# A change to a kernel

A Trainium2 kernel in raw Bass. Each change is traced through the code before it is run; then its result is given, and at the end why.

## The inputs

From the reference program:

~~~python
kernel_name = 'mk_vit_tower_d2_tok_img256_r4_41d4fe'
~~~

The reference program's inputs, by name, type and shape:

~~~text
x: float32 [8, 64, 128, 128]
L0_tok_W_q: float32 [64, 64]
L0_tok_W_k: float32 [64, 64]
L0_tok_W_v: float32 [64, 64]
L0_tok_W_o1: float32 [64, 16]
L0_tok_b_o1: float32 [16]
L0_tok_ln_g: float32 [16]
L0_tok_ln_b: float32 [16]
L0_tok_W_o2: float32 [16, 16]
L0_tok_b_o2: float32 [16]
L0_attn_WQ: float32 [64, 512]
L0_attn_WK: float32 [64, 512]
L0_attn_WV: float32 [64, 512]
L0_attn_Wout: float32 [512, 64]
L0_attn_bout: float32 [64]
L0_ffn_router_w: float32 [8, 64]
L0_ffn_w1: float32 [8, 64, 64]
L0_ffn_b1: float32 [8, 64]
L0_ffn_w2: float32 [8, 64, 64]
L0_ffn_b2: float32 [8, 64]
L1_attn_Wq: float32 [64, 64]
L1_attn_bq: float32 [64]
L1_attn_Wk: float32 [64, 64]
L1_attn_bk: float32 [64]
L1_attn_Wv: float32 [64, 64]
L1_attn_bv: float32 [64]
L1_attn_Wo: float32 [64, 64]
L1_attn_bo: float32 [64]
L1_ffn_ln1_w: float32 [64]
L1_ffn_ln2_w: float32 [64]
L1_ffn_wq: float32 [64, 64]
L1_ffn_wk: float32 [32, 64]
L1_ffn_wv: float32 [32, 64]
L1_ffn_wo: float32 [64, 64]
L1_ffn_router_w: float32 [8, 64]
L1_ffn_w1: float32 [8, 170, 64]
L1_ffn_w2: float32 [8, 64, 170]
L1_ffn_w3: float32 [8, 170, 64]
~~~

## The kernel

This version passes the check below. Parts that the changes do not touch are left out, as marked.

~~~python
from contextlib import ExitStack
import concourse.bass as bass
from concourse import mybir
F32 = mybir.dt.float32
BF16 = mybir.dt.bfloat16
I32 = mybir.dt.int32
U32 = mybir.dt.uint32
ACT = mybir.ActivationFunctionType
ALU = mybir.AluOpType
AX = mybir.AxisListType
P = 128
B = 8
S = 1024
C = 64
T = S // P
NT = B * T
EPS = 1e-5
EPS_RMS = 1e-6
E = 8
HID1 = int(8 / 3 * C)
WD = 128
GRID = 32
OFFSET_SCALE = 4.0
class Scope:
    def __init__(self, nc, ctx, tag):
        self.nc, self.ctx, self.tag = nc, ctx, tag
        self.sems, self.counting, self.held = [], [], ExitStack()
        ctx.push(self.clear)
    def sb(self, name, shape, dt=F32):
        return self.ctx.enter_context(self.nc.sbuf_tensor(f"{self.tag}_{name}", shape, dt))
    def ps(self, name, shape, dt=F32):
        return self.ctx.enter_context(self.nc.psum_tensor(f"{self.tag}_{name}", shape, dt))
    def sem(self, name):
        self.sems.append(self.held.enter_context(self.nc.semaphore(f"{self.tag}_{name}")))
        return self.sems[-1]
# ... lines 36 to 39 left out
                def _(sp):
                    for s in self.sems:
                        sp.sem_clear(s)
        self.held.close()
    def counts(self, names):
        counting = [self.sem(n) for n in names.split()]
        self.counting += counting
        return counting
    def block(self):
        if self.counting:
            with self.nc.Block() as block:
                @block.sync
                def _(sp):
                    for s in self.counting:
                        sp.sem_inc(s, 1)
        return self.ctx.enter_context(self.nc.Block())
def wait(eng, sem, n):
    eng.wait_ge(sem, n + 1)
def need(eng, sem, n):
    if n > 0:
        eng.wait_ge(sem, n)
def split(eng, sem, count, hi, mid, lo, x, rest):
    eng.tensor_copy(hi, x).then_inc(sem, 1)
    eng.wait_ge(sem, count + 1)
    eng.tensor_tensor(rest, x, hi, ALU.subtract).then_inc(sem, 1)
    eng.wait_ge(sem, count + 2)
    eng.tensor_copy(mid, rest).then_inc(sem, 1)
    eng.wait_ge(sem, count + 3)
    eng.tensor_tensor(lo, rest, mid, ALU.subtract).then_inc(sem, 1)
# ... lines 69 to 74 left out
        m.sem(n) for n in ("loaded", "folded", "zeroed", "made_a", "made_w", "made_r", "kept"))
# ... lines 76 to 81 left out
    def _(sp):
        for n, key in enumerate(("q", "k", "v", "o")):
            sp.dma_start(raw[:, n], w[key]).then_inc(loaded, 16)
        if biased:
            for n, key in enumerate(("bq", "bk", "bv")):
                sp.dma_start(bias[:, n:n + 1], w[key]).then_inc(loaded, 16)
    @block.gpsimd
    def _(pool):
        nc.gpsimd.memset(W_aug[:], 0.0).then_inc(zeroed, 1)
        pool.wait_ge(zeroed, 1)
        nc.gpsimd.memset(W_aug[0:1, :, 0, C:C + 1], 1.0).then_inc(zeroed, 1)
        nc.gpsimd.memset(W_aug[C:C + 1, :, 1, C:C + 1], 1.0).then_inc(zeroed, 1)
        pool.wait_ge(zeroed, 3)
# ... lines 95 to 103 left out
        for n, two in ((0, q_two), (2, v_two)):
# ... lines 105 to 139 left out
        ready, loaded = m.sem("ready"), m.sem("loaded")
        step = m.sem("step")
        squared = m.sem("squared")
        rooted = m.sem("rooted")
        block = m.block()
        names = [] if rms else ["sum0", "sum1", "mean0", "mean1", "cen0", "cen1"]
        names += ["ssq0", "ssq1", "rstd0", "rstd1", "out0", "out1"]
        at = {n: k + 1 for k, n in enumerate(names)}
# ... lines 148 to 151 left out
        def _(sp):
            if row is not None:
                src = weight_row if weight_row is not None else bias_row
                sp.dma_start(row[:], src.broadcast_to([P, C])).then_inc(loaded, 16)
# ... lines 156 to 196 left out
        def _(pool):
            nc.gpsimd.memset(eps[:], EPS_RMS if rms else EPS).then_inc(ready, 1)
            if one:
                pool.wait_ge(step, at["out1"])
                nc.gpsimd.memset(out[:, :, 0:1], 1.0).then_inc(ready, 1)
                pool.wait_ge(ready, 2)
def channel_major(nc, tag, ident, V_all, K_all, K_bf):
    with ExitStack() as ctx:
# ... lines 205 to 207 left out
        doubled, turned, kept, cast = (m.sem(n) for n in ("doubled", "turned", "kept", "cast"))
        block = m.block()
        at = lambda b: slice(b * S, (b + 1) * S)
        @block.scalar
        def _(act):
            def double(b):
                need(act, turned, b - 1)
                src = V_all[:, b * T:(b + 1) * T, :].unsqueeze(2).broadcast_to([P, T, 2, C])
# ... lines 216 to 224 left out
        def _(pe):
            for b in range(B):
                need(pe, doubled, b + 1)
                need(pe, kept, b - 1)
                for t in range(T):
                    mm = nc.tensor.transpose(p_t[b % 2][:, t * P:(t + 1) * P],
                                             xt[b % 2][:, t].rearrange("p e c -> p (e c)"), ident[:])
                mm.then_inc(turned, 1)
        @block.vector
        def _(dve):
            for b in range(B):
                need(dve, kept, b + 1)
                nc.vector.tensor_copy(K_bf[:, at(b)], K_all[:, at(b)]).then_inc(cast, 1)
            need(dve, cast, B)
def attention(nc, tag, H, hid, ident, ident_bf, A_all, W_aug, V_all, Q_all, K_all, K_bf, A_row=None, masks=None):
    N = B * H
    HS = S // 2
    causal = masks is not None
    chunks = [(t, e) for t in range(T) for e in range(2) if not causal or e >= t // (T // 2)]
    NC = len(chunks)
    NU = NC // 2
    of_tile = [[c for c, (t, e) in enumerate(chunks) if t == k] for k in range(T)]
    of_unit = [[t for t in range(T) if of_tile[t][-1] // 2 == k] for k in range(NU)]
    RE = 4
# ... lines 249 to 251 left out
    def first_query(c):
        t, e = chunks[c]
        return (t % (T // 2)) * P if causal and e == t // (T // 2) else 0
    def diagonal(c):
        t, e = chunks[c]
        return causal and e == t // (T // 2)
    def keys_seen(t):
        return (t + 1) * P if causal else S
    with ExitStack() as ctx:
# ... lines 261 to 263 left out
        down = m.sb("down", [P, T])
        shift = [m.sb(f"shift{u}", [T, P]) for u in range(2)]
        ex = m.sb("ex", [P, RE, HS])
        z = m.sb("z", [P, HS])
        rden = m.sb("rden", [P, 2, 2, 2])
# ... lines 269 to 272 left out
        p_s = [m.ps(f"p_s{r}", [P, HS]) for r in range(3)]
        p_z = m.ps("p_z", [P, HS])
# ... lines 275 to 294 left out
        block = m.block()
        @block.sync
        def _(sp):
            for i in range(N):
                need(sp, n_kept, i + 1)
                need(sp, q_kept, i + 1)
                for r in range(2):
                    sp.dma_start(q_full[i % 2][r * C:r * C + 1, :], shift[i % 2][:]).then_inc(n_placed, 16)
        @block.tensor
        def _(pe):
# ... lines 305 to 311 left out
            def rows(i, t):
# ... lines 313 to 331 left out
            def turn_shift(i):
                if A_row is None:
                    need(pe, m_taken, T * (i + 1))
                else:
                    need(pe, q_summed, 3 * (i + 1))
                nc.tensor.matmul(p_m[1][0:T, 0:P], down[:], ident[:], start=True, stop=True).then_inc(n_made, 1)
            def score(i, k):
# ... lines 339 to 344 left out
                for r in range(2):
                    c = 2 * k + r
                    t, e = chunks[c]
                    s0 = first_query(c)
                    mm = nc.tensor.matmul(p_s[c % 3][:, s0:HS], K_all[half(r), b * S + t * P:b * S + (t + 1) * P],
                                          q_full[i % 2][half(r), e * HS + s0:(e + 1) * HS], start=True, stop=not diagonal(c))
                for r in range(2):
                    c = 2 * k + r
                    s0 = first_query(c)
# ... lines 354 to 356 left out
            def total(i, t):
# ... lines 358 to 361 left out
                for c in of_tile[t]:
                    e, s0 = chunks[c][1], first_query(c)
# ... lines 364 to 405 left out
        def _(act):
            def cast(i):
                need(act, q_made, i + 1)
                nc.scalar.copy(q_bf[i % 2][:], p_m[0][:]).then_inc(q_cast, 1)
            def keep(i):
                nc.scalar.copy(q_full[i % 2][:], p_m[0][:]).then_inc(q_kept, 1)
            cast(0)
            keep(0)
            for i in range(N):
                for c in range(NC):
                    need(act, s_made, NU * i + c // 2 + 1)
                    need(act, pv_done, NC * i + max(c - RE + 1, 0))
                    s0 = first_query(c)
                    nc.scalar.activation(ex[:, c % RE, s0:HS], p_s[c % 3][:, s0:HS], ACT.Exp).then_inc(exp_done, 1)
# ... lines 420 to 424 left out
        def _(dve):
            def maxima(i, t):
                need(dve, m_made, T * i + t + 1)
                nc.vector.tensor_reduce(down[:, t:t + 1], p_m[(t + 1) % 2][:, 0:keys_seen(t)], AX.X, ALU.max,
                                        negate=True).then_inc(m_taken, 1)
            def constant(i):
                b = i // H
                nc.vector.tensor_tensor(of_row[:], V_all[:, b * T:(b + 1) * T], A_row[:].unsqueeze(1).broadcast_to([P, T, C]),
                                        ALU.mult).then_inc(q_summed, 1)
                need(dve, q_summed, 3 * i + 1)
                nc.vector.tensor_reduce(q_one[:], of_row[:], AX.X, ALU.add).then_inc(q_summed, 1)
            def add_constant(i):
                need(dve, m_taken, T * (i + 1))
                need(dve, q_summed, 3 * i + 2)
                nc.vector.tensor_tensor(down[:], down[:], q_one[:], ALU.add).then_inc(q_summed, 1)
            def keep_shift(i):
                need(dve, n_made, i + 1)
                need(dve, n_placed, 32 * (i - 1))
                nc.vector.tensor_copy(shift[i % 2][:], p_m[1][0:T, 0:P]).then_inc(n_kept, 1)
# ... lines 444 to 451 left out
            def finish(i):
# ... lines 453 to 455 left out
                nc.vector.tensor_copy(z[:], p_z[:]).then_inc(z_kept, 1)
                x = hid[:, b * T:(b + 1) * T, :].rearrange("p (e t) c -> p e t c", e=2)
                for k in range(2):
                    need(dve, y_made, 2 * i + k + 1)
                    p = p_m[1][:, k * HS:k * HS + 4 * (C + 1)].rearrange("p (j e c) -> p e j c", j=2, e=2)
                    nc.vector.reciprocal(rden[:, k], p[:, :, :, C]).then_inc(r_done, 1)
                    need(dve, r_done, 2 * i + k + 1)
                    nc.vector.tensor_tensor(y[:, k], p[:, :, :, 0:C],
                                            rden[:, k].unsqueeze(3).broadcast_to([P, 2, 2, C]),
                                            ALU.mult).then_inc(y_read, 1)
                need(dve, y_read, 2 * i + 2)
                need(dve, h_done, 2 * i)
                for k in range(2):
                    out = x[:, :, 2 * k:2 * k + 2, :]
                    nc.vector.tensor_tensor(out, out, y[:, k], ALU.add).then_inc(h_done, 1)
            queries(0)
            for i in range(N):
                if i + 1 < N:
# ... lines 474 to 480 stand in the diff
        x_p = [m.sb(f"x_p{k}", [P, T, P], BF16) for k in range(2)]
        x_T = [m.sb(f"x_T{k}", [P, S], BF16) for k in range(2)]
        w_raw, w_rest = m.sb("w_raw", [P, P]), m.sb("w_rest", [P, P])
        w_s = m.sb("w_s", [P, 3, P], BF16)
        w_lo = m.sb("w_lo", [P, P], BF16)
# ... lines 486 to 492 stand in the diff
        p_k = m.ps("p_k", [P, S])
        ready, loaded, w_split = m.sem("ready"), m.sem("loaded"), m.sem("w_split")
        (x_split,
         x_turned,
         x_kept,
         projected,
         p_kept,
         v_kept,
         rope_step,
# ... lines 502 to 509 stand in the diff
            for h in range(2):
                sp.dma_start(w_raw[h * C:(h + 1) * C], wqkv).then_inc(loaded, 16)
            sp.dma_start(tab[:], rope).then_inc(loaded, 16)
        @block.gpsimd
        def _(pool):
            nc.gpsimd.memset(q_n[:], 0.0).then_inc(ready, 1)
# ... lines 516 to 529 stand in the diff
                wait(dve, x_turned, b)
                split(nc.vector, x_split, 5 * b + 1, x_p[0][:, :, 0:C], x_p[0][:, :, C:P], x_p[1][:, :, C:P],
                      xn[:, bass.ds(b * T, T), :], rest[:])
                nc.vector.tensor_copy(x_p[1][:, :, 0:C], x_p[0][:, :, 0:C]).then_inc(x_split, 1)
            def by_position(b):
                wait(dve, p_kept, b + 1)
                wait(dve, rope_step, 6 * b)
                of = qkv[:, :, 0:96].rearrange("p t (h d) -> p t h d", d=16)
                cs = lambda k, lo, hi: tab[:, k, :, lo:hi].unsqueeze(2).broadcast_to([P, T, 6, hi - lo])
                tc, ts = (v[:].rearrange("p t (h d) -> p t h d", d=16) for v in (t_cos, t_sin))
                nc.vector.tensor_tensor(tc, of, cs(0, 0, 16), ALU.mult).then_inc(rope_step, 1)
                nc.vector.tensor_tensor(ts[:, :, :, 0:8], of[:, :, :, 8:16], cs(1, 0, 8), ALU.mult).then_inc(rope_step, 1)
# ... lines 542 to 568 stand in the diff
                wait(act, x_turned, b + 1)
                wait(act, projected, b)
                for k in range(2):
                    nc.scalar.copy(x_T[k][:], p_x[k][:]).then_inc(x_kept, 1)
            def keep_projections(b):
                wait(act, projected, b + 1)
                wait(act, rope_step, 6 * b)
# ... lines 576 to 588 stand in the diff
                keep_k(b)
                keep_x(b + 1)
                keep_q(b)
                keep_projections(b + 1)
            keep_k(B - 1)
            keep_q(B - 1)
            wait(act, q_kept, B)
            wait(act, v_kept, B)
        @block.tensor
        def _(pe):
            def turn_x(b):
                wait(pe, x_split, 5 * b + 5)
                wait(pe, x_kept, 2 * b)
                for k in range(2):
                    for t in range(T):
                        mm = nc.tensor.transpose(p_x[k][:, t * P:(t + 1) * P], x_p[k][:, t, :], ident_bf[:])
                mm.then_inc(x_turned, 1)
            def project(b):
                wait(pe, x_kept, 2 * b + 2)
                wait(pe, p_kept, b)
                for t in range(T):
                    for q in range(3):
                        mm = nc.tensor.matmul(p_p[:, t, :], x_T[q // 2][:, t * P:(t + 1) * P], w_s[:, q],
                                              start=(q == 0), stop=(q == 2))
                mm.then_inc(projected, 1)
            def turn_qk(b):
                wait(pe, rope_step, 6 * b + 6)
# ... lines 616 to 625 stand in the diff
                turn_qk(b)
# ... lines 627 to 632 stand in the diff
    with ExitStack() as ctx:
        m = Scope(nc, ctx, tag + "s")
        patch = [m.sb(f"patch{u}", [P, T, 4, C]) for u in range(2)]
        f_ref = m.sb("f_ref", [P, T, 4])
        ref = m.sb("ref", [P, T, 2])
        half = m.sb("half", [P, T, 2, C])
        feat, rest = m.sb("feat", [P, T, C]), m.sb("rest", [P, T, C])
        x_p = [m.sb(f"x_p{k}", [P, T, P], BF16) for k in range(2)]
        x_T = [m.sb(f"x_T{k}", [P, S], BF16) for k in range(2)]
        w_raw, w_rest = m.sb("w_raw", [P, N]), m.sb("w_rest", [P, N])
        w_s, w_lo = m.sb("w_s", [P, 3, N], BF16), m.sb("w_lo", [P, N], BF16)
        o_raw, o_rest, o_sum = m.sb("o_raw", [P, G]), m.sb("o_rest", [P, G]), m.sb("o_sum", [P, 3, G])
        o_p = m.sb("o_p", [P, 3, G], BF16)
        o_s = m.sb("o_s", [P, G], BF16)
        o_rows = m.sb("o_rows", [P, 3])
        rows = m.sb("rows", [P, 4, G])
# ... lines 649 to 661 left out
        ready, loaded, split_w, split_o = (m.sem(n) for n in ("ready", "loaded", "split_w", "split_o"))
        patch_in = [m.sem(f"patch_in{u}") for u in range(2)]
        step = m.sem("step")
# ... lines 665 to 673 left out
        block = m.block()
# ... lines 675 to 679 left out
        at = {n: k + 1 for k, n in enumerate(names)}
        @block.sync
        def _(sp):
# ... lines 683 to 687 left out
            sp.wait_ge(ready, 1)
            for dst, src in loads:
                sp.dma_start(dst, src).then_inc(loaded, 16)
            with sp.Fori(0, B // 2) as g:
                for u in range(2):
                    wait(sp, patch_read[u], g)
                    src = d["patches"][bass.ds((2 * g + u) * S, S), :].rearrange("(t p) c -> p t c", p=P)
                    sp.dma_start(patch[u][:].rearrange("p t k c -> p t (k c)"), src).then_inc(patch_in[u], 16)
        @block.gpsimd
        def _(pool):
            nc.gpsimd.memset(o_raw[:], 0.0).then_inc(ready, 1)
            nc.gpsimd.memset(eps[:], EPS).then_inc(ready, 1)
            nc.gpsimd.memset(h_p[:], 0.0).then_inc(ready, 1)
            nc.gpsimd.iota(base[:], pattern=[[(WD - 1) * WD, B], [0, T], [0, 8]], base=0, channel_multiplier=0,
                           allow_small_or_imprecise_dtypes=True).then_inc(ready, 1)
        @block.vector
        def _(dve):
            dve.wait_ge(ready, 1)
# ... lines 706 to 813 left out
        def _(pe):
# ... lines 815 to 831 left out
            def turn(g, u):
                wait(pe, h_kept[u], g)
                for t in range(T):
                    mm = nc.tensor.transpose(p_h[u][:, t * P:(t + 1) * P],
                                             h_p[:, bass.ds((2 * g + u) * T + t, 1), :].rearrange("p a c -> p (a c)"),
                                             ident_bf[:])
                mm.then_inc(h_turned[u], 1)
# ... lines 839 to 854 left out
def sampled_attention(nc, tag, d, ident, Q_tok, I_all, F_all, hid, fetched, A_all, W_aug, bias_row, fold):
    H = T
    N = B * H
    HS = S // 2
    NC = 2 * T
    R = len(fetched)
    NP = 8
    RE = 4
    LEAD = 12
    AHEAD = 13
    half_of = lambda r: slice(r * C, (r + 1) * C)
    with ExitStack() as ctx:
# ... lines 867 to 870 left out
        K_bf = m.sb("K_bf", [P, 2, S], BF16)
# ... lines 872 to 878 left out
        down = [m.sb(f"down{u}", [P, T]) for u in range(2)]
        shift = [m.sb(f"shift{u}", [T, P]) for u in range(2)]
        ex = m.sb("ex", [P, RE, HS])
        z = m.sb("z", [P, HS])
        rden = m.sb("rden", [P, 2, 2, 2])
# ... lines 884 to 894 left out
        p_q = m.ps("p_q", [P, S])
        p_s = [m.ps(f"p_s{r}", [P, HS]) for r in range(3)]
        p_z = m.ps("p_z", [P, HS])
# ... lines 898 to 923 left out
         ) = (m.sem(n) for n in ("ready", "ln", "squared", "rooted", "doubled", "k_turned", "k_kept", "k_cast"))
# ... lines 925 to 943 left out
        block = m.block()
# ... lines 945 to 1004 left out
            def turn_shift(i):
                need(pe, m_taken, T * (i + 1))
                nc.tensor.matmul(p_q[0:T, HS:HS + P], down[i % 2][:], ident[:], start=True, stop=True).then_inc(n_made, 1)
# ... lines 1008 to 1130 left out
            def raise_scores(u):
                need(act, s_made, u + 1)
                need(act, pv_done, 2 * u - 2)
                for c in (2 * u, 2 * u + 1):
                    nc.scalar.activation(ex[:, c % RE], p_s[c % 3][:], ACT.Exp).then_inc(exp_done, 1)
# ... lines 1136 to 1257 left out
            def maxima(n):
                i, t = divmod(n, T)
                need(dve, m_made, n + 1)
                if t == 0:
                    need(dve, n_made, i - 1)
                reduce(down[i % 2][:, t:t + 1], p_m[:], AX.X, ALU.max, negate=True).then_inc(m_taken, 1)
            def keep_shift(i):
                need(dve, n_made, i + 1)
                need(dve, n_placed, 32 * (i - 1))
                nc.vector.tensor_copy(shift[i % 2][:], p_q[0:T, HS:HS + P]).then_inc(n_kept, 1)
            def keep_totals(i):
                need(dve, pv_done, NC * (i + 1))
                need(dve, y_made, 2 * i)
                nc.vector.tensor_copy(z[:], p_z[:]).then_inc(z_kept, 1)
            def divide(i, r):
                need(dve, y_made, 2 * i + r + 1)
                p = p_q[:, r * HS:r * HS + 4 * (C + 1)].rearrange("p (j e c) -> p e j c", j=2, e=2)
                nc.vector.reciprocal(rden[:, r], p[:, :, :, C]).then_inc(r_done, 1)
                need(dve, r_done, 2 * i + r + 1)
                tt(y[:, r], p[:, :, :, 0:C], rden[:, r].unsqueeze(3).broadcast_to([P, 2, 2, C]),
                   ALU.mult).then_inc(y_read, 1)
# ... lines 1279 to 1393 left out
        w_raw = m.sb("w_raw", [P, E])
        w_rest = m.sb("w_rest", [P, E])
        w_s = m.sb("w_s", [P, 3, E], BF16)
        w_lo = m.sb("w_lo", [P, E], BF16)
        logits, ex, prob, others, eq, named, gate, g_rest = (m.sb(n, [P, NT, E]) for n in (
            "logits", "ex", "prob", "others", "eq", "named", "gate", "g_rest"))
# ... lines 1400 to 1416 left out
        ready, loaded, w_split = m.sem("ready"), m.sem("loaded"), m.sem("w_split")
        step = m.sem("step")
        raised = m.sem("raised")
        joined = m.sem("joined")
        block = m.block()
        @block.sync
        def _(sp):
            for h in range(2):
                sp.dma_start(w_raw[h * C:(h + 1) * C], router).then_inc(loaded, 16)
# ... lines 1426 to 1437 left out
        at = {n: k + 1 for k, n in enumerate(names)}
# ... lines 1439 to 1520 left out
            def turn(g, u):
                wait(pe, x_split, 5 * (2 * g + u) + 5)
                wait(pe, kept[u], 2 * g)
                for k, x in enumerate((x_hm[u], x_hl[u])):
                    for t in range(T):
                        mm = nc.tensor.transpose(p_t[u][:, k, t * P:(t + 1) * P], x[:, t, :], ident_bf[:])
                mm.then_inc(turned[u], 1)
# ... lines 1528 to 1556 left out
def experts(nc, tag, kind, hid, ident, w, X_all, G_all):
    gelu = kind == "gelu"
    hidden = w["w2"].shape[0]
    NK = (hidden + P - 1) // P
# ... lines 1561 to 1568 left out
    with ExitStack() as ctx:
        m = Scope(nc, ctx, tag + "e")
        NW = 1 if gelu else 2
        w_raw = m.sb("w_raw", [P, NK * P])
        w_rest = m.sb("w_rest", [P, NK * P])
        w_lo = m.sb("w_lo", [P, NK * P], BF16)
        w_in = [[m.sb(f"w_in{n}{k}", [P, NK * P], BF16) for k in range(3)] for n in range(NW)]
        w2 = m.sb("w2", [P, NK, C])
        two = m.sb("two", [P, C])
# ... lines 1578 to 1603 left out
        loaded, loaded3, zeroed, w_split, b_split = (m.sem(n) for n in
                                                     ("loaded", "loaded3", "zeroed", "w_split", "b_split"))
        block = m.block()
# ... lines 1607 to 1625 left out
        def _(pool):
            for x in zeroing:
                nc.gpsimd.memset(x[:], 0.0).then_inc(zeroed, 1)
        @block.tensor
        def _(pe):
# ... lines 1631 to 1659 left out
            def turn(n):
                wait(pe, y_kept, n + 1)
                wait(pe, added, n)
                for j in range(J):
                    mm = nc.tensor.matmul(p_o[:, j, :], yT[:, j * P:(j + 1) * P], two[:], start=True, stop=True)
                mm.then_inc(turned, 1)
# ... lines 1666 to 1726 left out
            def add(n):
                wait(dve, turned, n + 1)
                x = hid[:, bass.ds(n * J, J), :]
                nc.vector.tensor_tensor(x, x, p_o[:], ALU.add).then_inc(added, 1)
# ... lines 1731 to 1752 left out
def build(nc, ins, out, stages):
    with ExitStack() as ctx:
        g = Scope(nc, ctx, "g")
        hid = g.sb("hid", [P, NT, C])
        ident = g.sb("ident", [P, P])
        ident_bf = g.sb("ident_bf", [P, P], BF16)
# ... lines 1759 to 1761 left out
        with nc.Block() as block:
            @block.gpsimd
            def _(pool):
                nc.gpsimd.memset(ident[:], 0.0).then_inc(made, 1)
# ... lines 1766 to 1769 left out
                nc.gpsimd.tensor_copy(ident_bf[:], ident[:]).then_inc(made, 1)
                pool.wait_ge(made, 3)
            @block.sync
            def _(sp):
                if "h" in ins:
                    sp.dma_start(hid[:], ins["h"].rearrange("(t p) c -> p t c", p=P)).then_inc(loaded, 16)
                    sp.wait_ge(loaded, 16)
# ... lines 1777 to 1784 left out
        def attn_layer(k):
            tag, H, _, _, bias_row = layers[k]
            A_all, W_aug, A_row = made[k]
# ... lines 1788 to 1792 left out
            with ExitStack() as sub:
                m = Scope(nc, sub, tag)
                V_all = m.sb("V_all", [P, NT, C])
                K_all = m.sb("K_all", [P, B * S])
                K_bf = m.sb("K_bf", [P, B * S], BF16)
# ... lines 1798 to 1808 left out
        if folded:
            with ExitStack() as sub:
                m = Scope(nc, sub, "tk")
                Q_all = m.sb("Q_all", [P, NT, C])
# ... lines 1813 to 1817 left out
        def moe_layer(tag, kinds, hid, router, norm_row, w):
            with ExitStack() as sub:
# ... lines 1820 to 1822 left out
                with ExitStack() as inner:
                    xn = Scope(nc, inner, tag + "i").sb("xn", [P, NT, C])
                    normalise(nc, tag + "v", hid, xn, rms=kinds[0] == "rms", weight_row=norm_row)
                    gates(nc, tag, kinds[0], hid, xn, ident_bf, router, X_all, G_all)
                experts(nc, tag, kinds[1], hid, ident, w, X_all, G_all)
# ... lines 1828 to 1831 left out
        if "attn1" in stages:
            attn_layer(1)
        xs = g.sb("xs", [P, NT, C])
        last = "moe1" in stages or "gqa" in stages
        if last:
            normalise(nc, "n1", hid, xs)
# ... lines 1838 to 1886 stand in the diff
        with nc.Block() as block:
            @block.sync
            def _(sp):
                if last:
                    sp.wait_ge(summed, 1)
                sp.dma_start(out.rearrange("(t p) c -> p t c", p=P), hid[:] if not last or "attn0" in stages else xs[:]).then_inc(stored, 16)
                sp.wait_ge(stored, 16)
            @block.vector
            def _(dve):
                if last:
                    nc.vector.tensor_tensor(hid[:], hid[:], xs[:], ALU.add).then_inc(summed, 1)
def host_layout(v, np):
    ins = {}
    if "x" in v:
# ... lines 1901 to 1903 left out
        at = (line + np.float32(1)) * np.float32(0.5) * np.float32(WD - 1)
# ... lines 1905 to 1918 left out
        ins["o_rows"] = (np.array([0, 0, 0, 1, 1, 2, 3, 3]).repeat(16)[:, None] == np.arange(3)).astype(np.float32)
# ... lines 1920 to 1924 left out
    for n in "qkv":
        ins[f"W{n}1"] = v[f"L1_attn_W{n}"].reshape(C, 1, C)
        ins[f"b{n}1"] = v[f"L1_attn_b{n}"].reshape(C, 1)
    ins["Wo1T"] = v["L1_attn_Wo"].T.reshape(C, 1, C)
    ins["bo1"] = v["L1_attn_bo"].reshape(1, C)
    of_expert = lambda n: (np.arange(E)[:, None] == np.arange(E * n)[None, :] // n).astype(np.float32)
    ins["router0"] = v["L0_ffn_router_w"].T
    ins["w1_0"] = v["L0_ffn_w1"].transpose(1, 0, 2).reshape(C, E * C)
    ins["w2_0"] = v["L0_ffn_w2"].reshape(E * C, C)
# ... lines 1934 to 1944 stand in the diff
                     np.sin(np.concatenate([angle, angle], -1)) * np.repeat(np.float32([-1, 1]), 8)])
    ins["rope"] = rope.astype(np.float32).reshape(2, T, P, 16).transpose(2, 0, 1, 3)
    ins["wqkv"] = np.concatenate([v["L1_ffn_wq"], v["L1_ffn_wk"], v["L1_ffn_wv"]]).T
    ins["woT"] = v["L1_ffn_wo"].T
    ins["ln1"] = v["L1_ffn_ln1_w"].reshape(1, C)
    ins["router1"] = v["L1_ffn_router_w"].T
# ... lines 1951 to 1956 left out
def kernel(**inputs):
    import numpy as np
# ... lines 1959 to 1961 left out
    ins = host_layout(v, np)
# ... lines 1963 to 1966 left out
    for name, a in ins.items():
        arrays[name] = np.ascontiguousarray(a)
        aps[name] = nc.dram_tensor(name, arrays[name].shape, mybir.dt.from_np(arrays[name].dtype),
                                   kind="ExternalInput").ap()
# ... lines 1971 to 1975 left out
~~~

## The check

Each version is built for the chip and then run in the instruction-level simulator with its race detector on. The run must end, and the outputs must be finite and agree with the reference within bounds. A version can fail by a data race, a semaphore race, a deadlock, NaN or inf, wrong values, a read of memory that it has not written, or a refusal by the build. The simulator fills memory that was never written with NaN and refuses most reads of bytes that still belong to an earlier tile. The race detector takes semaphore waits and drains, with what follows from them, as order. Queue order serves between TensorE's matmuls and transposes, except in the row-tile case below; on another engine it does not order a compute instruction's write after an earlier compute instruction's read, whatever the distance. It also counts as data races, when nothing orders them, two engines on one PSUM bank and 32-partition quadrant, reads included; two matmuls from different row tiles of one tiling mode into one bank and quadrant; and two Pool instructions in which different Q7 cores both read or both write the same 16 partitions, the cores being counted from each operand's start partition. A wait on an engine's compute instruction covers its earlier compute instructions. Most reads of SBUF or PSUM bytes last written under another tensor's name are refused, padding included.

## Change 1, to the kernel above

~~~diff
--- before.py
+++ after.py
@@ -474,7 +474,7 @@
                     queries(i + 1)
                 finish(i)
             need(dve, h_done, 2 * N)
-def rotary_heads(nc, tag, xn, ident, ident_bf, wqkv, rope, V_all, Q_all, K_all, K_bf):
+def rotary_heads(nc, tag, xn, ident, ident_bf, wqkv, rope, V_all, Q_all, Q_bf, K_all, K_bf):
     with ExitStack() as ctx:
         m = Scope(nc, ctx, tag + "r")
         rest = m.sb("rest", [P, T, C])
@@ -486,7 +486,7 @@
         tab = m.sb("tab", [P, 2, T, 16])
         qkv = m.sb("qkv", [P, T, P])
         t_cos, t_sin = m.sb("t_cos", [P, T, 96]), m.sb("t_sin", [P, T, 96])
-        q_n, k_n = m.sb("q_n", [P, T, P]), m.sb("k_n", [P, T, P])
+        q_n, k_n = m.sb("q_n", [P, T, 4, 32]), m.sb("k_n", [P, T, 4, 32])
         p_x = [m.ps(f"p_x{k}", [P, S], BF16) for k in range(2)]
         p_p = m.ps("p_p", [P, T, P])
         p_q = m.ps("p_q", [P, S])
@@ -502,8 +502,8 @@
          qk_turned,
          q_kept,
          k_kept,
-         k_cast,
-         ) = m.counts("x_split x_turned x_kept projected p_kept v_kept rope_step qk_turned q_kept k_kept k_cast")
+         cast,
+         ) = m.counts("x_split x_turned x_kept projected p_kept v_kept rope_step qk_turned q_kept k_kept cast")
         block = m.block()
         @block.sync
         def _(sp):
@@ -516,14 +516,15 @@
             nc.gpsimd.memset(k_n[:], 0.0).then_inc(ready, 1)
             nc.gpsimd.memset(V_all[:], 0.0).then_inc(ready, 1)
             pool.wait_ge(ready, 3)
-            for e in range(2):
-                nc.gpsimd.memset(k_n[:, :, e * C:e * C + 1], 1.0).then_inc(ready, 1)
-            nc.gpsimd.memset(V_all[:, :, 0:1], 1.0).then_inc(ready, 1)
+            nc.gpsimd.memset(k_n[:, :, :, 0:1], 1.0).then_inc(ready, 1)
+            nc.gpsimd.memset(V_all[:, :, :, 0:1], 1.0).then_inc(ready, 1)
         @block.vector
         def _(dve):
             dve.wait_ge(loaded, 48)
-            split(nc.vector, w_split, 0, w_s[:, 0], w_s[:, 1], w_lo[:], w_raw[:], w_rest[:])
-            dve.wait_ge(w_split, 4)
+            nc.vector.tensor_scalar(w_raw[:, 0:C], w_raw[:, 0:C], 0.25, None, ALU.mult).then_inc(w_split, 1)
+            dve.wait_ge(w_split, 1)
+            split(nc.vector, w_split, 1, w_s[:, 0], w_s[:, 1], w_lo[:], w_raw[:], w_rest[:])
+            dve.wait_ge(w_split, 5)
             nc.vector.tensor_copy(w_s[0:C, 2], w_lo[0:C]).then_inc(w_split, 1)
             nc.vector.tensor_copy(w_s[C:P, 2], w_s[C:P, 0]).then_inc(w_split, 1)
             def split_x(b):
@@ -542,27 +543,27 @@
                 nc.vector.tensor_tensor(ts[:, :, :, 8:16], of[:, :, :, 0:8], cs(1, 8, 16), ALU.mult).then_inc(rope_step, 1)
                 wait(dve, rope_step, 6 * b + 3)
                 wait(dve, qk_turned, b)
-                both = lambda v: v[:, :, 0:C].unsqueeze(2).broadcast_to([P, T, 2, C])
-                nc.vector.tensor_tensor(q_n[:].rearrange("p t (e c) -> p t e c", e=2), both(t_cos), both(t_sin),
-                                        ALU.add).then_inc(rope_step, 1)
+                four = lambda v: v[:, :, 0:C].rearrange("p t (h d) -> p t h d", h=4)
+                nc.vector.tensor_tensor(q_n[:, :, :, 1:17], four(t_cos), four(t_sin), ALU.add).then_inc(rope_step, 1)
                 two = lambda v: v[:, :, C:96].rearrange("p t (g d) -> p t g d", g=2)
                 for e in range(2):
-                    nc.vector.tensor_tensor(
-                        k_n[:, :, e * C:(e + 1) * C].rearrange("p t (g d) -> p t g d", g=2)[:, :, :, 1:17],
-                        two(t_cos), two(t_sin), ALU.add).then_inc(rope_step, 1)
+                    nc.vector.tensor_tensor(k_n[:, :, e:4:2, 1:17], two(t_cos), two(t_sin),
+                                            ALU.add).then_inc(rope_step, 1)
             def parts(b):
                 wait(dve, k_kept, b + 1)
                 at = bass.ds(b * S, S)
-                nc.vector.tensor_copy(K_bf[:, at], K_all[:, at]).then_inc(k_cast, 1)
+                nc.vector.tensor_copy(K_bf[:, at], K_all[:, at]).then_inc(cast, 1)
+                wait(dve, q_kept, b + 1)
+                nc.vector.tensor_copy(Q_bf[:, at], Q_all[:, at]).then_inc(cast, 1)
             split_x(0)
-            dve.wait_ge(ready, 6)
+            dve.wait_ge(ready, 5)
             with dve.Fori(0, B - 1) as b:
                 by_position(b)
                 split_x(b + 1)
                 parts(b)
             by_position(B - 1)
             parts(B - 1)
-            wait(dve, k_cast, B)
+            wait(dve, cast, 2 * B)
         @block.scalar
         def _(act):
             def keep_x(b):
@@ -576,13 +577,14 @@
                 wait(act, v_kept, b)
                 nc.scalar.copy(qkv[:], p_p[:]).then_inc(p_kept, 1)
                 wait(act, p_kept, b + 1)
-                nc.scalar.copy(V_all[:, bass.ds(b * T, T), 1:33], qkv[:, :, 96:P]).then_inc(v_kept, 1)
+                nc.scalar.copy(V_all[:, bass.ds(b * T, T), :, 1:17],
+                               qkv[:, :, 96:P].rearrange("p t (g d) -> p t g d", g=2)).then_inc(v_kept, 1)
             def keep_k(b):
                 wait(act, qk_turned, b + 1)
                 nc.scalar.copy(K_all[:, bass.ds(b * S, S)], p_k[:]).then_inc(k_kept, 1)
             def keep_q(b):
                 nc.scalar.copy(Q_all[:, bass.ds(b * S, S)], p_q[:]).then_inc(q_kept, 1)
-            act.wait_ge(ready, 6)
+            act.wait_ge(ready, 5)
             keep_x(0)
             keep_projections(0)
             with act.Fori(0, B - 1) as b:
@@ -616,10 +618,10 @@
                 wait(pe, q_kept, b)
                 wait(pe, k_kept, b)
                 for t in range(T):
-                    nc.tensor.transpose(p_k[:, t * P:(t + 1) * P], k_n[:, t, :], ident[:])
-                    mm = nc.tensor.transpose(p_q[:, t * P:(t + 1) * P], q_n[:, t, :], ident[:])
+                    nc.tensor.transpose(p_k[:, t * P:(t + 1) * P], k_n[:, t].rearrange("p h d -> p (h d)"), ident[:])
+                    mm = nc.tensor.transpose(p_q[:, t * P:(t + 1) * P], q_n[:, t].rearrange("p h d -> p (h d)"), ident[:])
                 mm.then_inc(qk_turned, 1)
-            pe.wait_ge(w_split, 6)
+            pe.wait_ge(w_split, 7)
             turn_x(0)
             project(0)
             with pe.Fori(0, B - 1) as b:
@@ -627,6 +629,248 @@
                 turn_x(b + 1)
                 project(b + 1)
             turn_qk(B - 1)
+def grouped_attention(nc, tag, xs, ident, ident_bf, w_o, V_all, Q_all, Q_bf, K_all, K_bf, masks):
+    NH, HD, G = 4, 16, 32
+    HS = S // 2
+    units = [(t, e) for e in range(2) for t in range(T) if e >= t // (T // 2)]
+    NU = len(units)
+    rows_of = [(t, e) for t in range(T) for e in range(t // (T // 2) + 1)]
+    AHEAD = NU + 3
+    NR = 3
+    grp = lambda h: slice(h * G, (h + 1) * G)
+    def first_query(t, e):
+        return (t % (T // 2)) * P if e == t // (T // 2) else 0
+    def diagonal(t, e):
+        return e == t // (T // 2)
+    def keys_seen(t, e):
+        return min((t + 1) * P - e * HS, HS)
+    with ExitStack() as ctx:
+        m = Scope(nc, ctx, tag + "a")
+        down = [m.sb(f"down{u}", [P, NH, T]) for u in range(2)]
+        later = m.sb("later", [P, NH, T // 2])
+        shift = [m.sb(f"shift{u}", [NH * T, P]) for u in range(2)]
+        ex = m.sb("ex", [P, 2, NH, HS])
+        z = m.sb("z", [P, 2, HS])
+        rden = m.sb("rden", [P, T // 2, NH])
+        y = m.sb("y", [P, T // 2, NH, HD])
+        y_T = m.sb("y_T", [NH * HD, HS])
+        p_s = m.ps("p_s", [P, NH, HS])
+        p_r = [m.ps(f"p_r{r}", [P, HS]) for r in range(NR)]
+        p_z = m.ps("p_z", [P, HS])
+        (s_made,
+         exp_done,
+         pv_done,
+         z_kept,
+         r_made,
+         r_taken,
+         joined,
+         n_placed,
+         inverted,
+         ) = (m.sem(n) for n in ("s_made", "exp_done", "pv_done", "z_kept", "r_made", "r_taken", "joined", "n_placed",
+                                 "inverted"))
+        block = m.block()
+        use = {}
+        def number(*key):
+            use[key] = len(use)
+        def number_step(n):
+            b, u = divmod(n, NU)
+            if n + AHEAD < B * NU:
+                for h in range(NH):
+                    number("rows", n + AHEAD, h)
+            if n >= 0:
+                for k, kind in enumerate(("z", "y", "out")):
+                    if u == 1 + k and b > 0:
+                        number(kind, b - 1, 1)
+                    if u == 5 + k:
+                        number(kind, b, 0)
+            if u == 9 and 0 <= b + 1 < B:
+                number("shift", b + 1)
+        for n in range(-AHEAD, B * NU):
+            number_step(n)
+        for kind in ("z", "y", "out"):
+            number(kind, B - 1, 1)
+        @block.sync
+        def _(sp):
+            for b in range(B):
+                need(sp, r_taken, use["shift", b] + 1)
+                for h in range(NH):
+                    sp.dma_start(Q_all[h * G:h * G + 1, b * S:(b + 1) * S], shift[b % 2][h * T:(h + 1) * T, :]).then_inc(n_placed, 16)
+        @block.tensor
+        def _(pe):
+            def bank(*key):
+                need(pe, r_taken, use[key] - NR + 1)
+                return p_r[use[key] % NR]
+            def rows(n, h):
+                b, k = divmod(n, NU)
+                t, e = rows_of[k]
+                w = keys_seen(t, e)
+                out = bank("rows", n, h)
+                mm = nc.tensor.matmul(out[:, 0:w], Q_bf[grp(h), b * S + t * P:b * S + (t + 1) * P],
+                                      K_bf[grp(h), b * S + e * HS:b * S + e * HS + w], start=True, stop=not diagonal(t, e))
+                if diagonal(t, e):
+                    mm = nc.tensor.matmul(out[:, w - P:w], ident_bf[:], masks[0], start=False, stop=True)
+                mm.then_inc(r_made, 1)
+            def turn_shift(b):
+                out = bank("shift", b)
+                need(pe, joined, b + 1)
+                nc.tensor.matmul(out[0:NH * T, 0:P], down[b % 2][:].rearrange("p h t -> p (h t)"), ident[:],
+                                 start=True, stop=True).then_inc(r_made, 1)
+            def turn_z(b, e):
+                out = bank("z", b, e)
+                need(pe, z_kept, 2 * b + e + 1)
+                for j in range(T // 2):
+                    mm = nc.tensor.transpose(out[:, j * P:(j + 1) * P], z[:, e, j * P:(j + 1) * P], ident[:])
+                mm.then_inc(r_made, 1)
+            def turn_y(b, e):
+                out = bank("y", b, e)
+                need(pe, r_taken, use["z", b, e] + 1)
+                for j in range(T // 2):
+                    mm = nc.tensor.transpose(out[0:NH * HD, j * P:(j + 1) * P], y[:, j].rearrange("p h d -> p (h d)"), ident[:])
+                mm.then_inc(r_made, 1)
+            def project_out(b, e):
+                out = bank("out", b, e)
+                need(pe, r_taken, use["y", b, e] + 1)
+                for j in range(T // 2):
+                    mm = nc.tensor.matmul(out[:, j * C:(j + 1) * C], y_T[:, j * P:(j + 1) * P], w_o[:], start=True, stop=True)
+                mm.then_inc(r_made, 1)
+            def score(n):
+                b, u = divmod(n, NU)
+                t, e = units[u]
+                s0 = first_query(t, e)
+                if u == 0:
+                    need(pe, n_placed, 64 * (b + 1))
+                for h in range(NH):
+                    if h % 2 == 0:
+                        need(pe, exp_done, 2 * n - 1 + h // 2)
+                    mm = nc.tensor.matmul(p_s[:, h, s0:HS], K_all[grp(h), b * S + t * P:b * S + (t + 1) * P],
+                                          Q_all[grp(h), b * S + e * HS + s0:b * S + (e + 1) * HS],
+                                          start=True, stop=not diagonal(t, e))
+                    if h % 2 == 1 and not diagonal(t, e):
+                        mm.then_inc(s_made, 1)
+                if diagonal(t, e):
+                    for h in range(NH):
+                        mm = nc.tensor.matmul(p_s[:, h, s0:s0 + P], ident_bf[:], masks[1], start=False, stop=True)
+                        if h % 2 == 1:
+                            mm.then_inc(s_made, 1)
+            def total(n):
+                b, u = divmod(n, NU)
+                t, e = units[u]
+                s0 = first_query(t, e)
+                need(pe, exp_done, 2 * n + 2)
+                if t == 0:
+                    need(pe, z_kept, 2 * b + e)
+                for h in range(NH):
+                    nc.tensor.matmul(p_z[grp(h), s0:HS], V_all[:, b * T + t, h // 2, :], ex[:, n % 2, h, s0:HS],
+                                     start=(t == 0), stop=(t == max(k for k, f in units if f == e))).then_inc(pv_done, 1)
+            def step(n):
+                b, u = divmod(n, NU)
+                if n + 1 < B * NU:
+                    score(n + 1)
+                ahead = n + AHEAD < B * NU
+                for h in range(2):
+                    if ahead:
+                        rows(n + AHEAD, h)
+                total(n)
+                for h in range(2, NH):
+                    if ahead:
+                        rows(n + AHEAD, h)
+                for k, turn in enumerate((turn_z, turn_y, project_out)):
+                    if u == 1 + k and b > 0:
+                        turn(b - 1, 1)
+                    if u == 5 + k:
+                        turn(b, 0)
+                if u == 9 and b + 1 < B:
+                    turn_shift(b + 1)
+            for n in range(-AHEAD, 0):
+                for h in range(NH):
+                    rows(n + AHEAD, h)
+                if n % NU == 9 and n >= -NU:
+                    turn_shift(n // NU + 1)
+            score(0)
+            for n in range(B * NU):
+                step(n)
+            turn_z(B - 1, 1)
+            turn_y(B - 1, 1)
+            project_out(B - 1, 1)
+        @block.scalar
+        def _(act):
+            def raise_scores(n):
+                t, e = units[n % NU]
+                s0 = first_query(t, e)
+                need(act, pv_done, NH * (n - 1))
+                for k in range(2):
+                    need(act, s_made, 2 * n + k + 1)
+                    nc.scalar.activation(ex[:, n % 2, 2 * k:2 * k + 2, s0:HS], p_s[:, 2 * k:2 * k + 2, s0:HS],
+                                         ACT.Exp).then_inc(exp_done, 1)
+            def keep_totals(b, e):
+                need(act, pv_done, NH * (b * NU + (T // 2 if e == 0 else NU)))
+                if b > 0:
+                    need(act, r_made, use["z", b - 1, e] + 1)
+                nc.scalar.copy(z[:, e], p_z[:]).then_inc(z_kept, 1)
+            raise_scores(0)
+            for n in range(B * NU):
+                if n + 1 < B * NU:
+                    raise_scores(n + 1)
+                if n % NU == T // 2 - 1:
+                    keep_totals(n // NU, 0)
+                if n % NU == NU - 1:
+                    keep_totals(n // NU, 1)
+        @block.vector
+        def _(dve):
+            tt, reduce = nc.vector.tensor_tensor, nc.vector.tensor_reduce
+            def bank(*key):
+                need(dve, r_made, use[key] + 1)
+                return p_r[use[key] % NR]
+            def maxima(n, h):
+                b, k = divmod(n, NU)
+                t, e = rows_of[k]
+                if k == 0 and h == 0 and b >= 2:
+                    need(dve, r_made, use["shift", b - 2] + 1)
+                src = bank("rows", n, h)
+                dst = down[b % 2][:, h, t:t + 1] if e == 0 else later[:, h, t - T // 2:t - T // 2 + 1]
+                reduce(dst, src[:, 0:keys_seen(t, e)], AX.X, ALU.max, negate=True).then_inc(r_taken, 1)
+            def join(b):
+                need(dve, r_taken, use["rows", (b + 1) * NU - 1, NH - 1] + 1)
+                late = down[b % 2][:, :, T // 2:T]
+                tt(late, late, later[:], ALU.min).then_inc(joined, 1)
+            def keep_shift(b):
+                src = bank("shift", b)
+                need(dve, n_placed, 64 * (b - 1))
+                nc.vector.tensor_copy(shift[b % 2][:], src[0:NH * T, 0:P]).then_inc(r_taken, 1)
+            def divide(b, e):
+                src = bank("z", b, e)[:].rearrange("p (j h c) -> p j h c", h=NH, c=G)
+                nc.vector.reciprocal(rden[:], src[:, :, :, 0]).then_inc(inverted, 1)
+                need(dve, inverted, 2 * b + e + 1)
+                tt(y[:], src[:, :, :, 1:HD + 1], rden[:].unsqueeze(3).broadcast_to([P, T // 2, NH, HD]),
+                   ALU.mult).then_inc(r_taken, 1)
+            def keep_y(b, e):
+                src = bank("y", b, e)
+                nc.vector.tensor_copy(y_T[:], src[0:NH * HD, :]).then_inc(r_taken, 1)
+            def add(b, e):
+                src = bank("out", b, e)
+                x = xs[:, b * T + e * (T // 2):b * T + (e + 1) * (T // 2), :]
+                tt(x, x, src[:, 0:(T // 2) * C].rearrange("p (j c) -> p j c", c=C), ALU.add).then_inc(r_taken, 1)
+            def step(n):
+                b, u = divmod(n, NU)
+                if n + AHEAD < B * NU:
+                    for h in range(NH):
+                        maxima(n + AHEAD, h)
+                if n >= 0:
+                    for k, take in enumerate((divide, keep_y, add)):
+                        if u == 1 + k and b > 0:
+                            take(b - 1, 1)
+                        if u == 5 + k:
+                            take(b, 0)
+                if u == 8 and 0 <= b + 1 < B:
+                    join(b + 1)
+                if u == 9 and 0 <= b + 1 < B:
+                    keep_shift(b + 1)
+            for n in range(-AHEAD, B * NU):
+                step(n)
+            divide(B - 1, 1)
+            keep_y(B - 1, 1)
+            add(B - 1, 1)
+            need(dve, r_taken, len(use))
 def sampling_points(nc, tag, d, ident_bf, Q_all, I_all, F_all):
     G = 16
     N = C + G
@@ -1838,49 +2082,37 @@
         if "gqa" in stages:
             with ExitStack() as sub:
                 m = Scope(nc, sub, "q1")
-                A_all = m.sb("A_all", [P, 4, 2, C])
-                W_aug = m.sb("W_aug", [P, 4, 2, C + 1])
-                V_all = m.sb("V_all", [P, NT, C])
+                V_all = m.sb("V_all", [P, NT, 2, 32])
                 Q_all = m.sb("Q_all", [P, B * S])
+                Q_bf = m.sb("Q_bf", [P, B * S], BF16)
                 K_all = m.sb("K_all", [P, B * S])
                 K_bf = m.sb("K_bf", [P, B * S], BF16)
                 masks = m.sb("masks", [P, 2, P], BF16)
                 masks_32 = m.sb("masks_32", [P, 2, P])
+                w_o = m.sb("w_o", [C, C])
                 w_loaded, w_ready = m.sem("w_loaded"), m.sem("w_ready")
                 with nc.Block() as block:
                     @block.gpsimd
                     def _(pool):
-                        nc.gpsimd.memset(W_aug[:], 0.0).then_inc(w_ready, 1)
                         nc.gpsimd.memset(masks_32[:], 0.0).then_inc(w_ready, 1)
-                        pool.wait_ge(w_ready, 2)
+                        pool.wait_ge(w_ready, 1)
                         for k, sign in enumerate((1, -1)):
                             nc.gpsimd.affine_select(out=masks_32[:, k], in_=masks_32[:, k], compare_op=ALU.is_ge,
                                                     fill=-1e30, base=0, pattern=[[-sign, P]],
                                                     channel_multiplier=sign).then_inc(w_ready, 1)
+                        pool.wait_ge(w_ready, 3)
+                        nc.gpsimd.tensor_copy(masks[:], masks_32[:]).then_inc(w_ready, 1)
                         pool.wait_ge(w_ready, 4)
-                        nc.gpsimd.tensor_copy(masks[:], masks_32[:]).then_inc(w_ready, 1)
-                        pool.wait_ge(w_ready, 5)
-                        nc.gpsimd.memset(W_aug[0:1, :, 0, C:C + 1], 1.0).then_inc(w_ready, 1)
-                        pool.wait_ge(w_ready, 6)
-                        nc.gpsimd.memset(W_aug[C:C + 1, :, 1, C:C + 1], 1.0).then_inc(w_ready, 1)
-                        pool.wait_ge(w_ready, 7)
                     @block.sync
                     def _(sp):
-                        for r in range(2):
-                            for e in range(2):
-                                sp.dma_start(A_all[r * C:(r + 1) * C, :, e], ins["pick"]).then_inc(w_loaded, 16)
-                        sp.wait_ge(w_ready, 7)
-                        for h in range(4):
-                            for e in range(2):
-                                o = e * C + 1 + 16 * (h // 2)
-                                sp.dma_start(W_aug[o:o + 16, h, e, 0:C], ins["woT"][h * 16:(h + 1) * 16]).then_inc(w_loaded, 16)
-                        sp.wait_ge(w_loaded, 16 * 12)
+                        sp.dma_start(w_o[:], ins["woT"]).then_inc(w_loaded, 16)
+                        sp.wait_ge(w_loaded, 16)
                 with ExitStack() as inner:
                     xn = Scope(nc, inner, "q1i").sb("xn", [P, NT, C])
                     normalise(nc, "q1v", xs, xn, rms=True, weight_row=ins["ln1"])
-                    rotary_heads(nc, "q1", xn, ident, ident_bf, ins["wqkv"], ins["rope"], V_all, Q_all, K_all, K_bf)
-                attention(nc, "q1", 4, xs, ident, ident_bf, A_all, W_aug, V_all, Q_all, K_all, K_bf,
-                          masks=(masks[:, 0], masks[:, 1]))
+                    rotary_heads(nc, "q1", xn, ident, ident_bf, ins["wqkv"], ins["rope"], V_all, Q_all, Q_bf, K_all, K_bf)
+                grouped_attention(nc, "q1", xs, ident, ident_bf, w_o, V_all, Q_all, Q_bf, K_all, K_bf,
+                                  (masks[:, 0], masks[:, 1]))
         if "moe1" in stages:
             moe_layer("m1", ("rms", "silu"), xs, ins["router1"], ins["ln2"],
                       {"w1": ins["w1_1"], "w3": ins["w3_1"], "w2": ins["w2_1"], "spread": ins["spread1"]})
@@ -1934,11 +2166,6 @@
     ins["b1_0"] = v["L0_ffn_b1"].reshape(E * C // P, P).T
     ins["b2_0"] = v["L0_ffn_b2"]
     ins["spread0"] = of_expert(C)
-    pick = np.zeros((C, 4, C), np.float32)
-    for h in range(4):
-        for d in range(16):
-            pick[16 * h + d, h, 1 + 32 * (h // 2) + d] = 0.25
-    ins["pick"] = pick
     freq = 1.0 / 10000.0 ** (np.arange(0, 16, 2, dtype=np.float32) / 16)
     angle = np.outer(np.arange(S, dtype=np.float32), freq)
     rope = np.stack([np.cos(np.concatenate([angle, angle], -1)),
~~~

### Trace

1. Hunks in order.
 - `rotary_heads` takes `Q_bf`. `q_n`, `k_n` become `[P, T, 4, 32]`, and `k_cast` becomes `cast`.
 - Pool memsets: ones go to slot 0 of each 32-group of `k_n` and `V_all`; `ready` totals 5.
 - DVE scales `w_raw[:, 0:C]` by 0.25; `w_split` totals 7.
 - `by_position`, V copy and transposes are re-indexed, and `parts` gains a `q_kept` wait and the `Q_bf` copy.
 - New `grouped_attention`: PSUM `p_s`, `p_r`, `p_z`; nine semaphores; numbering `use`.
 - The caller drops `A_all`, `W_aug` and `pick`, and adds `Q_bf` and `w_o`; `w_ready` totals 4.

2. `w_split`: the scale gives 1, and `wait_ge(w_split, 1)` orders the in-place result before `split(..., 1, ...)`, whose waits are 2, 3, 4. The fourth part gives 5, which is awaited. Two copies give 7, and PE waits 7. `loaded` is 48 for three DMAs. Rotation is linear, so 0.25 on the q columns replaces the 0.25 of `pick`. Closed.

3. `ready`: three memsets, a Pool wait of 3, then two more give 5. DVE and ACT both wait 5. Slots 17..31 stay zero from the memset, since DVE and ACT write only `1:17`.

4. Head mapping. `k_n[:, :, e:4:2]` with e=0 fills heads 0, 2 with groups 0, 1; e=1 fills heads 1, 3. Heads 0, 1 thus use group 0, matching `V_all[..., h // 2, :]`. `rope_step` counts 3+1+2 = 6 per batch, as its waits expect.

5. Does the new `wait(dve, q_kept, b + 1)` in `parts` close a cycle? ACT reaches `keep_q(b)` after `keep_x(b + 1)`, which needs PE `turn_x(b + 1)`, which needs `split_x(b + 1)`. DVE runs `split_x(b + 1)` before `parts(b)`. For b=7, `keep_q(B - 1)` follows `keep_k` alone. No cycle. `cast` rises by 2 per batch, and the last wait is 2B above its initial 1.

6. Caller block: memset 1, selects 3, copy 4, each awaited. `w_o` is `[64, 64]`, one DMA, wait 16. `masks[0]` keeps p − j ≥ 0 (query partition), and `masks[1]` keeps j − p ≥ 0 (key partition). Both match their uses.

7. Sizes. `units`: e=0 gives 4, e=1 gives 8, so NU=12 and AHEAD=15. `rows_of` is 4 + 8 = 12, also matching. PSUM is 4 + 3 + 1 = 8 banks. SBUF grows by 16 KiB for `Q_bf` less about 4 KiB. The printed tensors during `rotary_heads` come to about 194 KiB against 208 KiB usable; left-out globals prevent an exact sum. Grouped attention itself needs about 25 KiB with `xn` gone, which is lower.

8. Does PE bank order equal `use` order? Step n on PE: rows h=0,1, then 2,3; z at u=1/5, y at 2/6, out at 3/7; shift at u=9. `number_step` is the same. In the prologue, n=-15 has b=-2, so 0 <= -1 fails; PE has `n >= -NU`. At n=-3 both number shift 0. The last z, y, out (7,1) agree. DVE has the same order, and each take increments `r_taken` once (`divide` only on its multiply).

9. Bank reuse: use k waits `r_taken >= k-2`, so use k-3 is taken before its bank is rewritten. DVE reads after `r_made >= k+1`. No collision on `p_r`.

10. Shift chain. First trip: `join(0)` at n=-4 follows maxima(11) and waits its `r_taken`; PE `turn_shift(0)` at n=-3 waits `joined` 1; `keep_shift(0)` waits `r_made`; SP issues four DMAs, each `[8, 128]` into a 1024-wide row h*32; `score(0)` waits 64. Middle, b=3: `turn_shift(3)` in step 33, `score(36)` in step 35. SP cannot issue batch 3 before `r_taken` of shift 3, by which time PE passed the 192 wait at `score(24)`; DMA counts do not mix. `keep_shift(b)` waits 64*(b-1) before overwriting `shift[b % 2]`.

11. Can a DVE write overtake an earlier DVE read of `later`? Queue order does not count here. Batch b+1's first `later` write is its k=5. Between stands `keep_shift(b)`, whose `r_made` wait implies PE saw `joined` b+1, so the read ended. For `down`, maxima(k=0) waits shift b-2. For `rden`, `y`, `y_T`, the awaited new bank use follows earlier PE instructions that themselves waited on the old take. All ordered.

12. Score pipe. Unit n writes banks 0,1 after `exp_done` 2n-1 and banks 2,3 after 2n; ACT reads pairs after `s_made` 2n+1 and 2n+2. Diagonal units put the increments on the mask matmuls of h=1 and h=3, so ACT on banks 0,1 meets PE only on 2,3. Each 32-row tile owns its bank; the mask has K=128, another tiling mode, over the same rows. Its `start=False` lands on columns whose bits are set.

13. Is row or column position 96 legal? The Trainium skill's TensorE page allows tile positions 0/32/64/96 and measures 16 tiles, so `grp(3)` stands.

14. Totals. `p_z[grp(h)]` uses the full K; four heads share the bank but sit in four quadrants. The skill's PSUM page makes the `first_mm` clear per quadrant written, so t=0 of head 1 leaves head 0 alone. At t=0, s0=0 for both e, so every column is started. `ex[n % 2]` is rewritten after `pv_done` 4(n-1), which covers total(n-2).

15. Cycle at the totals? At step 16, total(16) waits `z_kept` 3. ACT reaches `keep_totals(1, 0)` at its n=15, after `raise_scores(16)`, whose scores PE made in step 15, and after `pv_done` 64 from total(15). It also waits `r_made` of z(0,0), made in step 5. At step 24, total(24) waits 4 from ACT n=23, likewise earlier. The end: z(7,1) waits 16 keeps, all produced. No cycle.

16. Output. z transposed gives `(j h c)` = 4·4·32; slot 0 is the denominator, `1:17` the values. `y` becomes 64 rows, and `y_T.T @ w_o` is y times `wo` transposed. Four `start=True` matmuls fill disjoint columns and never accumulate. `x` covers tiles b*8 + 4e to +4. Row maxima: t≥4 takes the min of negated halves, and `keys_seen(4, 1)` is 128.

17. Forecast: no fault was found. The riskiest new access is `later` being rewritten after `join`, closed by `need(pe, joined, b + 1)` through `keep_shift`'s bank wait. The residual doubts are the unformed SBUF total and the mixed-height matmuls in one bank. A pass is expected.

Verdict before the run: it passes the check (chance of passing: 83 in 100).

### Result

The version passed the check. It also gave the right result on a Trainium2 chip.

## Why change 1 passed

A near version read memory that it had not written, or went out of bounds:

~~~text
RuntimeError: Attempt to read data for sbuf tensor q1a_down1 (id: 227) accessed memory that's potentially conflicting with
  - q1i_xn (line 30, 
~~~

From that version to this one:

~~~diff
--- before.py
+++ after.py
@@ -684,5 +684,5 @@
                     if u == 5 + k:
                         number(kind, b, 0)
-            if u == 9 and b + 1 < B:
+            if u == 9 and 0 <= b + 1 < B:
                 number("shift", b + 1)
         for n in range(-AHEAD, B * NU):
@@ -785,5 +785,5 @@
                 for h in range(NH):
                     rows(n + AHEAD, h)
-                if n % NU == 9:
+                if n % NU == 9 and n >= -NU:
                     turn_shift(n // NU + 1)
             score(0)
@@ -862,7 +862,7 @@
                         if u == 5 + k:
                             take(b, 0)
-                if u == 8 and b + 1 < B:
+                if u == 8 and 0 <= b + 1 < B:
                     join(b + 1)
-                if u == 9 and b + 1 < B:
+                if u == 9 and 0 <= b + 1 < B:
                     keep_shift(b + 1)
             for n in range(-AHEAD, B * NU):
~~~

The easiest place to break is the lookahead prologue of `grouped_attention`. With NU = 12 and AHEAD = 15, `for n in range(-AHEAD, B * NU)` starts at n = -15, and `divmod(-15, 12)` gives b = -2, u = 9. There `if u == 9 and b + 1 < B` alone is true, because b + 1 = -1. The near version therefore numbered a shift for batch -1, and its tensor queue, guarded only by `if n % NU == 9:`, ran `turn_shift(-1)`. Its `need(pe, joined, 0)` emits no wait, and `-1 % 2` picks `down[1]`, whose first maxima belong to batch 1. The matmul thus read bytes last written as `q1i_xn`, exactly the pair in the message `q1a_down1` / `q1i_xn`.

This version writes `0 <= b + 1 < B` in the numbering and before `keep_shift`, and `n >= -NU` on the tensor queue. All three skip n = -15 and all keep n = -3, where b + 1 = 0 is the real first shift, so bank numbers stay equal on both engines. The added bound on `join` changes nothing: its u = 8 would need n = -16, outside the range. The rule against reading another tensor's bytes comes from the check and the message; the rest follows from the code.

The trace in hindsight. The forecast was right. Step 8 decided it: it evaluated n = -15 and cited both `0 <= -1` and `n >= -NU`. Step 10 then showed `join(0)` at n = -4 ahead of `turn_shift(0)` at n = -3. Step 17 called the rewrite of `later` the riskiest access, although the near version broke on the guard that step 8 had closed. The pass settles the two doubts of step 17 for the check: the SBUF total, which rested on left-out globals, fits, and the K = 128 mask matmul into a bank begun by a 32-row matmul is accepted. The separate chip run also gave the right result.

To carry over. When a software pipeline starts at negative step numbers, evaluate `divmod` and every guard at the first trips on each engine's queue and in the shared numbering: an upper bound alone lets a batch of -1 through, and `% 2` turns it into a valid but unwritten buffer.
